# A change to a kernel

A Trainium2 kernel in raw Bass. Each change is traced through the code before it is run; then its result is given, and at the end why.

## The inputs

From the reference program:

~~~python
kernel_name = 'mk_lm_tower_d1_tok_ids1024_r4_4f51e9'
~~~

The reference program's inputs, by name, type and shape:

~~~text
x: int32 [8, 256]
L0_tok_level_emb: float32 [32, 256]
L0_attn_Wq: float32 [256, 256]
L0_attn_bq: float32 [256]
L0_attn_Wk: float32 [256, 256]
L0_attn_bk: float32 [256]
L0_attn_Wv: float32 [256, 256]
L0_attn_bv: float32 [256]
L0_attn_Wo: float32 [256, 256]
L0_attn_bo: float32 [256]
L0_attn_Er: float32 [512, 16]
L0_ffn_norm1_w: float32 [256]
L0_ffn_norm2_w: float32 [256]
L0_ffn_wq: float32 [256, 256]
L0_ffn_wk: float32 [256, 256]
L0_ffn_wv: float32 [256, 256]
L0_ffn_wo: float32 [256, 256]
L0_ffn_router_w: float32 [256, 8]
L0_ffn_sh_gate: float32 [256, 512]
L0_ffn_sh_up: float32 [256, 512]
L0_ffn_sh_down: float32 [512, 256]
L0_ffn_e_gate: float32 [8, 256, 512]
L0_ffn_e_up: float32 [8, 256, 512]
L0_ffn_e_down: float32 [8, 512, 256]
~~~

## The kernel

This version passes the check below. Parts that the changes do not touch are left out, as marked.

~~~python
import concourse.bass as bass
from concourse import mybir
from contextlib import ExitStack
F32 = mybir.dt.float32
F32R = mybir.dt.float32r
BF16 = mybir.dt.bfloat16
I32 = mybir.dt.int32
U32 = mybir.dt.uint32
ALU = mybir.AluOpType
ACT = mybir.ActivationFunctionType
AX = mybir.AxisListType
B, S, D = 8, 256, 256
T = B * S
H, DK = 16, 16
L = 32
E, F = 8, 512
P = 128
NT = T // P
DC = D // P
FC = F // P
# ... lines 21 to 28 stand in the diff
BP = 2
NPAIR = B // BP
QI = 16
STEPS = P // QI
COLS = BP * H * QI
PADV = 32
RB = 3
# ... lines 36 to 43 stand in the diff
    return [str(i) for i in range(n)]
def first(i):
    return isinstance(i, int) and i == 0
class Chain:
    def __init__(self, eng, sem):
        self.eng, self.sem, self.base, self.k, self.trip, self.per = eng, sem, 0, 0, None, 0
    def enter(self, trip, per):
        self.base, self.k, self.trip, self.per = self.base + self.k, 0, trip, per
    def leave(self, trips):
        assert self.k == self.per, self.k
        self.base, self.k, self.trip = self.base + trips * self.per, 0, None
    def __call__(self, ins, apart=None):
# ... lines 56 to 61 left out
def build_program(nc, a, outs):
    ctx = ExitStack()
    with ctx:
        def sem(name):
            return ctx.enter_context(nc.semaphore(name))
        def kept(name, shape, dt):
            return ctx.enter_context(nc.sbuf_tensor(name, shape, dt))
        g = Shared()
        g.sem = sem
        g.ps = ctx.enter_context(nc.psum_tensor("ps", [P, 8, 512], F32))
# ... lines 72 to 84 stand in the diff
        g.SG, g.SU = kept("SG", [P, DC, F], F32), kept("SU", [P, DC, F], F32)
        g.SD = kept("SD", [P, FC, D], F32)
        g.s_sw, g.s_zd = sem("shared_w"), sem("zeroed")
        g.s_ld = [sem("fa_load" + n) for n in names(RB)]
        with ExitStack() as mid:
            g.A = mid.enter_context(nc.sbuf_tensor("arena", [P, ARENA], F32))
            g.QK = g.A[0:KP + 1, 0:QK_WORDS].bitcast(BF16).rearrange("p (r k h t) -> p r k h t", r=RB, k=2, h=H)
            g.OT = mid.enter_context(nc.sbuf_tensor("OT", [P, NT, NG, P], F32))
            with ExitStack() as low:
                def lo(name, shape, dt):
                    return low.enter_context(nc.sbuf_tensor(name, shape, dt))
# ... lines 96 to 108 left out
def split(eng, do, src, rest, rest2, out):
    do(eng.tensor_copy(out[0], src))
    do(eng.tensor_tensor(rest, src, out[0], ALU.subtract))
    do(eng.tensor_copy(out[1], rest))
    do(eng.tensor_tensor(rest2, rest, out[1], ALU.subtract))
# ... lines 114 to 120 stand in the diff
    with ExitStack() as c:
        def sb(n, sh, dt):
            return c.enter_context(nc.sbuf_tensor("t_" + n, sh, dt))
        tok, tokf = sb("tok", [B, S], I32), sb("tokf", [B, S], F32)
        acc, Dl, nD, rD, zer, lev = (sb(n, [B, S], F32) for n in ("acc", "Dl", "nD", "rD", "zer", "lev"))
        sel, lvl = sb("sel", [B, B, L3], F32), sb("lvl", [L3, 1], F32)
        emb, xt, bo = sb("emb", [L, D], F32), sb("xt", [L, D], F32), sb("bo", [L, D], F32)
# ... lines 128 to 134 stand in the diff
        qkT = sb("qkT", [KP, 2, H, L], BF16)
        er, e1, e2 = sb("er", [P, 4, DK], F32), sb("e1", [P, 4, DK], F32), sb("e2", [P, 4, DK], F32)
# ... lines 137 to 142 left out
        with nc.Block() as block:
            @block.sync
            def _(sp):
                sp.dma_start(emb[:], a["emb"]).then_inc(s_in[1], 16)
                sp.dma_start(g.identF[:], a["ident"]).then_inc(s_in[4], 16)
                sp.dma_start(tok[:], a["x"]).then_inc(s_in[0], 16)
# ... lines 149 to 157 stand in the diff
            def _(act):
                for n, w in enumerate((a["WqT"], a["WkT"], a["WvT"])):
                    act.dma_start(W[:, n], w).then_inc(s_in[2], 16)
                act.dma_start(bias[:], a["bias"]).then_inc(s_in[6], 16)
                act.dma_start(bo[:], a["bo"]).then_inc(s_in[6], 16)
                copy = lambda out, in_: nc.scalar.activation(out, in_, ACT.Copy)
# ... lines 164 to 172 left out
            def _(pool):
                G = nc.gpsimd
# ... lines 175 to 177 left out
                G.tensor_tensor(mv[:, 3:4], mv[:, 2:3], half[:], ALU.pow).then_inc(s_rs, 1)
                pool.wait_ge(s_in[3], 16)
                split(G, do, er[:], e1[:], e2[:], [x[:] for x in eparts])
# ... lines 181 to 187 stand in the diff
                split(G, do, rr[:], rr1[:], rr2[:], [rparts[:, n] for n in range(3)])
# ... lines 189 to 271 left out
def level_attention(nc, g):
    sem, ps = g.sem, g.ps
    (s_evac, s_mx, s_tr, s_m, s_qp, s_qb, s_ap, s_ab, s_vp, s_vs, s_pv, s_ot, s_ms, s_apart) = (
        sem("la_" + n) for n in ("evac halfmax turned max q_made q_kept a_made a_kept "
                                 "v_made v_kept pv out init apart").split())
    s_built, s_ready, s_exp = ([sem("la_" + n + k) for k in names(2)] for n in ("built", "ready", "exp"))
    NS = 2 * STEPS
    UN = H // 2
    FIRST = ((6, 7), (2, 3))
    with ExitStack() as c:
        def sb(n, sh, dt):
            return c.enter_context(nc.sbuf_tensor("la_" + n, sh, dt))
# ... lines 284 to 290 stand in the diff
        SA, SM = (rows[:, VW + k * COLS:VW + (k + 1) * COLS].bitcast(BF16).rearrange("p (n c) -> p n c", n=2) for k in range(2))
# ... lines 292 to 295 left out
        with nc.Block() as block:
# ... lines 297 to 302 left out
            def _(pe):
                mm = nc.tensor.matmul
                def make_unit(pair, half, u, made, banks=(6, 7), kept=None):
                    kept = made + 1 if kept is None else kept
# ... lines 307 to 463 left out
GT = 2
GN = NT // GT
GC = GT * P
# ... lines 467 to 471 left out
        for grp in range(NG):
# ... lines 473 to 493 left out
    rows = g.ps[:, 0:GT].rearrange("p k (h d) -> p (k h) d", d=PADV)
# ... lines 495 to 500 left out
def head_buffers(g, c, nc, tag):
    def sb(n, sh):
        return c.enter_context(nc.sbuf_tensor(tag + n, sh, F32))
    s = Shared()
    s.OTs, s.AT, s.ATT, s.rec = sb("OTs", [P, GT, NG, P]), sb("AT", [P, GT, D]), sb("ATT", [P, DC, GC]), sb("rec", [P, GT * H])
    s.ots, s.rows, s.recip, s.at, s.att, s.attc = (g.sem(tag + n) for n in ("ots", "rows", "recip", "at", "att", "attc"))
    return s
def project(nc, g, a):
    sem, ps = g.sem, g.ps
# ... lines 510 to 515 stand in the diff
        s = head_buffers(g, c, nc, "pj_")
        st, mv, half = sb("st", [P, GT, 6], F32), sb("mv", [P, GT, 8], F32), sb("half", [P, GT], F32)
        hn, hT = sb("hn", [P, GT, D], F32), sb("hT", [P, DC, GC], F32)
# ... lines 519 to 525 stand in the diff
            def _(sp):
# ... lines 527 to 550 stand in the diff
                pool.wait_ge(s_half, 1)
                def powers(t):
                    pool.wait_ge(s_var, t + 1)
                    nc.gpsimd.tensor_tensor(mv[:, :, 3], mv[:, :, 2], half[:], ALU.pow).then_inc(s_rs, 1)
                    pool.wait_ge(s_ms, t + 1)
# ... lines 556 to 564 stand in the diff
                for n in range(2):
                    low(GN - 1, n)
            @block.tensor
            def _(pe):
                mm = nc.tensor.matmul
# ... lines 570 to 604 left out
                def trip(t, ahead):
                    if ahead:
                        pe_turn_rows(nc, pe, g, s, t + 2)
                    output(t + 1)
                    turn_normed(t)
                    if ahead:
                        pe_turn_att(nc, pe, g, s, t + 2)
                    for n in range(2):
                        query_key(t, n)
                    value(t)
# ... lines 615 to 622 left out
            def _(act):
                def copy(out, in_):
                    return nc.scalar.activation(out, in_, ACT.Copy)
                def residual(i):
                    act.wait_ge(s_h, i + 1)
                    copy(g.HS[:, bass.ds(i * GT, GT)], ps[:, 3].rearrange("p (k d) -> p k d", d=D)).then_inc(s_hs, 1)
                def turned(i):
                    act.wait_ge(s_ht, i + 1)
# ... lines 631 to 641 stand in the diff
                copy(hT[0:1, 0, 0:1], g.identF[0:1, 0:1]).then_inc(s_vk, 1)
# ... lines 643 to 646 left out
                def trip(t, ahead):
                    residual(t + 1)
                    turned(t)
                    if ahead:
                        act_keep_att(nc, act, g, s, t + 2, s_h)
                    for n in range(2):
                        high(t, n)
# ... lines 654 to 660 stand in the diff
                for n in range(2):
                    high(GN - 1, n)
# ... lines 663 to 666 left out
            def _(dve):
                V = nc.vector
# ... lines 669 to 675 stand in the diff
                        do(V.bn_stats(st[:, k], g.HS[:, bass.ds(i * GT + k, 1)].rearrange("p o d -> p (o d)")), s_apart)
                        do(V.bn_aggr(mv[:, k, 0:2], st[:, k]))
                    V.tensor_scalar(mv[:, :, 2], mv[:, :, 1], LN_EPS, None, ALU.add).then_inc(s_var, 1)
                def layer_norm(i):
                    dve.wait_ge(s_rs, i + 1)
                    do(V.tensor_tensor(mv[:, :, 6], mv[:, :, 3], mv[:, :, 3], ALU.mult))
# ... lines 682 to 688 stand in the diff
                    dve.wait_ge(s_r2, i + 1)
# ... lines 690 to 699 stand in the diff
                    dve_divide_heads(nc, dve, g, s, i)
# ... lines 701 to 705 left out
                def trip(t, ahead, fetch):
                    if ahead:
                        dve_divide_heads(nc, dve, g, s, t + 2)
                    if fetch:
                        dve_fetch_sums(nc, dve, g, s, t + 3)
                    moments(t + 1)
                    layer_norm(t + 1)
# ... lines 713 to 730 stand in the diff
        sem("fa_" + n) for n in "scores max turned minus row less exp pv out values pad".split())
    s_ld, QK = g.s_ld, g.QK
    HP = H // 2
# ... lines 734 to 740 stand in the diff
        m = sb("m", [P, 2, H, 2], BF16)
# ... lines 742 to 745 left out
        with nc.Block() as block:
            @block.sync
            def _(sp):
                for b in range(RB, B):
                    sp.wait_ge(s_lg, (b - RB + 1) * HP)
                    load_packed(g, sp, b, b % RB)
            @block.tensor
# ... lines 753 to 768 stand in the diff
                    nc.tensor.transpose(MX, m[:, b % 2, hh * H // 2:(hh + 1) * H // 2].rearrange("p h f -> p (h f)"), g.identB[:]).then_inc(s_mt, 1)
                def less_max(x):
                    b, hp = divmod(x, HP)
# ... lines 772 to 776 left out
                    if x >= 2:
                        pe.wait_ge(s_exp, x - 1)
                    for k in range(2):
                        h = 2 * hp + k
                        for jh in range(2):
# ... lines 782 to 812 stand in the diff
                do(nc.gpsimd.memset(Vs[:, :, :, :, DK:PADV], 0.0))
# ... lines 814 to 822 left out
            def _(act):
# ... lines 824 to 838 left out
                for x in range(PAIRS):
                    act.wait_ge(s_lg, x + 1)
                    y = x // 2
                    if x % 2 == 0 and y >= 2:
                        act.wait_ge(s_pv, y - 1)
                    nc.scalar.activation(PT[:, y % 2, 2 * (x % 2):2 * (x % 2) + 2], ps[:, 2 + 2 * (x % 2):4 + 2 * (x % 2)].rearrange("p k (j i) -> p k j i", j=2),
# ... lines 845 to 851 stand in the diff
# ... lines 852 to 856 left out
def route(nc, g, a):
    sem, ps = g.sem, g.ps
    (s_in, s_h, s_x2, s_var, s_r2, s_hn, s_ht, s_htc, s_h2, s_lg, s_lgk, s_dv, s_half, s_kept, s_apart) = (
        sem("rt_" + n) for n in "in h x2 var r2 hn ht htc h2 logits lkept dve half kept apart".split())
    with ExitStack() as c:
        def sb(n, sh, dt):
            return c.enter_context(nc.sbuf_tensor("rt_" + n, sh, dt))
        s = head_buffers(g, c, nc, "rt_")
        st, mv, half = sb("st", [P, GT, 6], F32), sb("mv", [P, GT, 6], F32), sb("half", [P, GT], F32)
        X2, hn, hT = sb("X2", [P, GT, D], F32), sb("hn", [P, GT, D], F32), sb("hT", [P, DC, GC], F32)
        w2, W, rw = sb("w2", [P, D], F32), sb("W", [P, DC, D], F32), sb("rw", [P, DC, E], F32)
        with nc.Block() as block:
# ... lines 869 to 876 left out
            def _(pool):
                nc.gpsimd.memset(half[:], -0.5).then_inc(s_half, 1)
                pool.wait_ge(s_half, 1)
                with pool.Fori(0, GN) as t:
# ... lines 881 to 887 stand in the diff
# ... lines 888 to 914 left out
                def trip(t, ahead):
                    if ahead:
                        pe_turn_rows(nc, pe, g, s, t + 2)
                    output(t + 1)
                    turn_normed(t)
                    if ahead:
                        pe_turn_att(nc, pe, g, s, t + 2)
                    logits(t)
# ... lines 923 to 943 left out
            def _(dve):
                V = nc.vector
                do = Chain(dve, s_dv)
                def moments(i):
# ... lines 948 to 954 stand in the diff
                        do(V.bn_aggr(mv[:, k, 0:2], st[:, k]))
# ... lines 956 to 978 left out
                def trip(t, ahead, fetch):
                    if ahead:
                        dve_divide_heads(nc, dve, g, s, t + 2)
                    if fetch:
                        dve_fetch_sums(nc, dve, g, s, t + 3)
                    moments(t + 1)
                    rms_norm(t + 1)
                    keep_logits(t)
# ... lines 987 to 993 left out
def experts(nc, g, a, outs):
# ... lines 995 to 1008 stand in the diff
            return c.enter_context(nc.sbuf_tensor("ex_" + n, sh, dt))
        WG, WU, WD = sb("WG", [P, E, DC, F], F32), sb("WU", [P, E, DC, F], F32), sb("WD", [P, E, FC, D], F32)
        SG, SU, SD = g.SG, g.SU, g.SD
# ... lines 1012 to 1032 stand in the diff
                        sp.dma_start(o[:, e], a[i][e].rearrange("(c p) f -> p c f", p=P)).then_inc(s_w, 16)
# ... lines 1034 to 1055 stand in the diff
                for t in range(NT):
# ... lines 1057 to 1070 stand in the diff
                def up(tg, fs):
# ... lines 1072 to 1079 left out
                def down(tg):
# ... lines 1081 to 1146 left out
            def _(act):
# ... lines 1148 to 1158 left out
                def rows_gate(s, n):
                    act.wait_ge(s_xT, s + 1)
                    A(xT[:, n], ps[:, 6, 0:D].rearrange("p (c i) -> p c i", c=DC), ACT.Copy).then_inc(s_xTc, 1)
                    act.wait_ge(s_g, s + 1)
                    A(sl[:, n], ps[:, n], ACT.Silu).then_inc(s_si, 1)
                rows_gate(0, 0)
# ... lines 1165 to 1173 stand in the diff
                do = Chain(dve, s_dv)
                def acc(tg):
# ... lines 1176 to 1183 stand in the diff
                def largest(f):
                    for t in range(f * NT // FC, (f + 1) * NT // FC):
                        do(V.max(v8[:, t], g.LG[:, t]))
                        do(V.max_index(ix[:, t], v8[:, t], g.LG[:, t]))
# ... lines 1188 to 1194 stand in the diff
                    V.memset(ones[:], 1.0).then_inc(s_m, 1)
# ... lines 1196 to 1202 left out
                    V.tensor_tensor(ed[:], p[:, :, 2], p[:, :, 1], ALU.subtract).then_inc(s_dd, 1)
                    dve.wait_ge(s_ee, 1)
# ... lines 1205 to 1210 stand in the diff
                    do(V.tensor_tensor_scan(flat(run), flat(tot), zer[:], 0.0, ALU.add, ALU.add))
# ... lines 1212 to 1222 left out
                    for n in range(2):
# ... lines 1224 to 1234 stand in the diff
                        dve.wait_ge(s_sil, n + 1)
                        if tg:
                            dve.wait_ge(s_y, tg)
# ... lines 1238 to 1245 left out
                def hidden(s, n):
                    dve.wait_ge(s_u, s + 1)
                    dve.wait_ge(s_si, s + 1)
                    V.tensor_tensor(hd[:, n], ps[:, 2 + n], sl[:, n], ALU.mult).then_inc(s_h, 1)
# ... lines 1250 to 1276 stand in the diff
    from concourse.bass_utils import run_bass_kernel_spmd
    def given(name):
        return np.asarray(inputs[name])
    def rows(w):
        return np.ascontiguousarray(w.reshape(DC, P, -1).transpose(1, 0, 2))
    sel = np.zeros((B, B, L3), np.float32)
    sel[np.arange(B), np.arange(B)] = 1
# ... lines 1284 to 1290 stand in the diff
        ident=np.eye(P, dtype=np.float32), bo=np.ascontiguousarray(np.broadcast_to(given("L0_attn_bo"), (L, D))),
        bias=np.ascontiguousarray(np.broadcast_to(np.stack([given("L0_attn_b" + k) for k in "qkv"]), (L, 3, D))),
        w1=np.ascontiguousarray(np.broadcast_to(given("L0_ffn_norm1_w"), (P, D))),
# ... lines 1294 to 1297 left out
        rw=rows(given("L0_ffn_router_w")),
# ... lines 1299 to 1305 stand in the diff
~~~

## The check

Each version is built for the chip and then run in the instruction-level simulator with its race detector on. The run must end, and the outputs must be finite and agree with the reference within bounds. A version can fail by a data race, a semaphore race, a deadlock, NaN or inf, wrong values, a read of memory that it has not written, or a refusal by the build. The simulator fills memory that was never written with NaN and refuses most reads of bytes that still belong to an earlier tile.

## Change 1, to the kernel above

~~~diff
--- before.py
+++ after.py
@@ -21,8 +21,8 @@
 QK_SCALE = 1.0 / DK ** 0.5
 EMB_SCALE = 0.15
 LN_EPS, RMS_EPS = 1e-5, 1e-6
-LEFT = (0, 0, 1, 0, 2, 1)
-RIGHT = (0, 1, 0, 2, 0, 1)
+LEFT = (0, 1, 2, 0, 1, 0)
+RIGHT = (0, 0, 0, 1, 1, 2)
 SLOTS = len(LEFT)
 KP = SLOTS * DK
 L3 = 3 * L
@@ -36,8 +36,9 @@
 ARENA = 4 * H * S
 QK_WORDS = RB * H * S
 SLOTS_X = (2 * T + E * (P - 1)) // P
-RING = 4
 NG = H // 4
+PAY = 4
+DX = D + PAY
 class Shared:
     pass
 def names(n):
@@ -72,13 +73,12 @@
         g.identF = kept("identF", [P, P], F32)
         g.identB = kept("identB", [P, P], BF16)
         g.negIB = kept("negIB", [P, P], BF16)
-        g.xs = nc.dram_tensor("expert_in", [SLOTS_X * P, D], F32, kind="Internal").ap()
-        g.ys = nc.dram_tensor("expert_out", [SLOTS_X * P, D], F32, kind="Internal").ap()
+        g.xs = nc.dram_tensor("expert_in", [SLOTS_X * P, DX], F32, kind="Internal").ap()
         g.qd = nc.dram_tensor("qk_parts", [2, B, 3, D, S], BF16, kind="Internal").ap()
         g.HS = kept("HS", [P, NT, D], F32)
         g.V2 = kept("V2", [P, NT, H, DK], F32)
         g.H2T = g.V2[:].rearrange("p t h d -> p (t h d)").rearrange("p (c t) -> p c t", c=DC)
-        g.XS = kept("XS", [P, NT, D], F32)
+        g.XS = kept("XS", [P, NT, DX], F32)
         g.pick = kept("pick", [P, 2, NT, E], F32)
         g.share = kept("share", [P, NT, 2], F32)
         g.LG = kept("LG", [P, NT, E], F32)
@@ -114,7 +114,7 @@
     do(eng.tensor_copy(out[2], rest2))
 def tables(nc, g, a):
     sem, ps = g.sem, g.ps
-    s_in = [sem("in_" + n) for n in ("tok", "tab", "w", "er", "id", "wo", "bias")]
+    s_in = [sem("in_" + n) for n in ("tok", "tab", "w", "er", "id", "wo", "bias", "dump")]
     s_dve, s_act, s_pool = sem("tab_dve"), sem("tab_act"), sem("tab_pool")
     s_lv, s_lvp, s_ln, s_xt, s_xtc, s_proj, s_sp, s_qkT, s_qkTc, s_ac, s_er, s_erT, s_idb, s_rs, s_zero = (
         sem("tab_" + n) for n in "levels levelsB norm xT xTc proj split qkT qkTc ac er erT idb rstd zero".split())
@@ -128,7 +128,8 @@
         st, mv, half = sb("st", [L, 6], F32), sb("mv", [L, 4], F32), sb("half", [L, 1], F32)
         xT = sb("xT", [P, DC, L], F32)
         W = g.A[:, 0:3 * DC * D].rearrange("p (n c d) -> p n c d", n=3, c=DC)
-        zfill = g.SG[:].rearrange("p c f -> p (c f)")[:, 0:3 * D]
+        zfill = g.SG[:].rearrange("p c f -> p (c f)")[:, 0:3 * DX]
+        dump = sb("dump", [P, 3], F32)
         bias, tab, r1, r2 = (g.A[0:L, (6 + 3 * k) * D:(9 + 3 * k) * D].rearrange("p (n d) -> p n d", n=3) for k in range(4))
         parts = [sb("part" + i, [L, 3, D], BF16) for i in names(3)]
         KT = sb("KT", [L, H, KP], BF16)
@@ -149,9 +150,10 @@
                 sp.dma_start(sel[:], a["sel"]).then_inc(s_in[0], 16)
                 sp.dma_start(lvl[:], a["lvl"]).then_inc(s_in[0], 16)
                 sp.dma_start(er[:], a["er"]).then_inc(s_in[3], 16)
+                sp.dma_start(dump[:], a["dump"]).then_inc(s_in[7], 16)
                 sp.dma_start(g.WoT[:], a["WoT"]).then_inc(s_in[5], 16)
                 sp.wait_ge(s_zero, 1)
-                sp.dma_start(g.xs.rearrange("(n p r) d -> p n (r d)", r=3, p=P), zfill.unsqueeze(1).to_broadcast([P, SLOTS_X // 3, 3 * D])
+                sp.dma_start(g.xs.rearrange("(n p r) d -> p n (r d)", r=3, p=P), zfill.unsqueeze(1).to_broadcast([P, SLOTS_X // 3, 3 * DX])
                              ).then_inc(g.s_zd, 16)
                 sp.wait_ge(s_in[5], 16)
             @block.scalar
@@ -181,7 +183,9 @@
                 for n in range(SLOTS):
                     do(G.tensor_copy(EP[:, :, n], eparts[RIGHT[n]][:]))
                 G.memset(half[:], -0.5).then_inc(s_er, 1)
-                G.memset(zfill, 0.0).then_inc(s_zero, 1)
+                do(G.memset(zfill, 0.0))
+                pool.wait_ge(s_in[7], 16)
+                G.tensor_copy(zfill.rearrange("p (r d) -> p r d", r=3)[:, :, D], dump[:]).then_inc(s_zero, 1)
                 pool.wait_ge(s_in[6], 32)
                 pool.wait_ge(s_ln, 2)
                 do(G.tensor_tensor(rr[:], emb[:], bo[:], ALU.add))
@@ -284,7 +288,7 @@
         def flat(x, pattern):
             return x[:].rearrange(pattern)
         QB = flat(g.V2, "p t h d -> p (t h d)").bitcast(BF16)[0:KP].rearrange("p (f b h i) -> p f b h i", f=2, b=BP, h=H)
-        AQ = flat(g.XS, "p t d -> p (t d)").bitcast(BF16)[0:L3].rearrange("p (f b h i) -> p f b h i", f=2, b=BP, h=H)
+        AQ = flat(g.XS, "p t d -> p (t d)")[:, 0:NT * D].bitcast(BF16)[0:L3].rearrange("p (f b h i) -> p f b h i", f=2, b=BP, h=H)
         rows = flat(g.HS, "p t d -> p (t d)")
         VW = BP * 2 * H * PADV
         Vs = rows[:, 0:VW].rearrange("p (b j h d) -> p b j h d", b=BP, j=2, h=H)
@@ -510,6 +514,7 @@
     (s_h, s_hs, s_var, s_rs, s_x, s_ms, s_r2, s_hn, s_ht, s_htc, s_moved, s_v, s_vk, s_dv, s_half, s_apart) = (
         sem("pj_" + n) for n in "h hs var rs x ms r2 hn ht htc moved v vkept dve half apart".split())
     s_q, s_hi, s_r1, s_mi, s_lo = ([sem("pj_" + n + k) for k in "qk"] for n in ("made_", "high_", "rest_", "mid_", "low_"))
+    s_st = [sem("pj_stored" + n) for n in names(2)]
     with ExitStack() as c:
         def sb(n, sh, dt):
             return c.enter_context(nc.sbuf_tensor("pj_" + n, sh, dt))
@@ -519,7 +524,7 @@
         w1 = sb("w1", [P, D], F32)
         W = sb("W", [P, 3, DC, D], F32)
         r1 = sb("r1", [P, 2, DC * GC], F32)
-        parts = sb("parts", [P, 2, 3, DC * GC], BF16)
+        parts = g.A[:, QK_WORDS:QK_WORDS + 6 * DC * GC].bitcast(BF16).rearrange("p (r k a x) -> p r k a x", r=2, k=2, a=3)
         qd = g.qd.rearrange("k b a (m p) t -> k p b (a m) t", p=P)
         with nc.Block() as block:
             @block.sync
@@ -527,24 +532,14 @@
                 sp.dma_start(w1[:], a["w1"]).then_inc(s_moved, 16)
                 for n, w in enumerate((a["wq"], a["wk"], a["wv"])):
                     sp.dma_start(W[:, n], w).then_inc(s_moved, 16)
-                def store(t):
+                def store(t, r):
                     for k in range(2):
                         sp.wait_ge(s_lo[k], t + 1)
-                        sp.dma_start(qd[k, :, bass.ds(t, 1)], parts[:, k].rearrange("p a (m t) -> p (a m) t", m=DC).unsqueeze(1)).then_inc(s_moved, 16)
-                for t in range(2):
-                    store(t)
-                for b in range(RB):
-                    sp.wait_ge(s_moved, 64 + (b + 2) * 32)
-                    if b == 0:
-                        load_packed(g, sp, 0, 0)
-                        store(2)
-                    elif b == 1:
-                        load_packed(g, sp, 1, 1)
-                        store(3)
-                load_packed(g, sp, 2, 2)
-                with sp.Fori(4, GN) as t:
-                    store(t)
-                sp.wait_ge(s_moved, 64 + GN * 32)
+                        sp.dma_start(qd[k, :, bass.ds(t, 1)], parts[:, r, k].rearrange("p a (m t) -> p (a m) t", m=DC).unsqueeze(1)).then_inc(s_st[r], 16)
+                for t in range(GN):
+                    store(t, t % 2)
+                for r in range(2):
+                    sp.wait_ge(s_st[r], GN // 2 * 32)
             @block.gpsimd
             def _(pool):
                 nc.gpsimd.memset(half[:], -0.5).then_inc(s_half, 1)
@@ -556,9 +551,9 @@
                     nc.gpsimd.tensor_tensor(mv[:, :, 5], mv[:, :, 4], half[:], ALU.pow).then_inc(s_r2, 1)
                 def low(i, n):
                     pool.wait_ge(s_mi[n], i + 1)
-                    nc.gpsimd.tensor_tensor(parts[:, n, 2], r1[:, n], parts[:, n, 1], ALU.subtract).then_inc(s_lo[n], 1)
+                    nc.gpsimd.tensor_tensor(parts[:, i % 2, n, 2], r1[:, n], parts[:, i % 2, n, 1], ALU.subtract).then_inc(s_lo[n], 1)
                 powers(0)
-                with pool.Fori(0, GN - 1) as t:
+                for t in range(GN - 1):
                     powers(t + 1)
                     for n in range(2):
                         low(t, n)
@@ -631,11 +626,12 @@
                     copy(hT[:], ps[:, 4].rearrange("p (c t) -> p c t", c=DC)).then_inc(s_htc, 1)
                 def high(i, n):
                     act.wait_ge(s_q[n], i + 1)
-                    act.wait_ge(s_moved, i * 32 + 64)
-                    copy(parts[:, n, 0], ps[:, 5 + n]).then_inc(s_hi[n], 1)
+                    if i >= 2:
+                        act.wait_ge(s_st[i % 2], i // 2 * 32)
+                    copy(parts[:, i % 2, n, 0], ps[:, 5 + n]).then_inc(s_hi[n], 1)
                 def mid(i, n):
                     act.wait_ge(s_r1[n], i + 2)
-                    copy(parts[:, n, 1], r1[:, n]).then_inc(s_mi[n], 1)
+                    copy(parts[:, i % 2, n, 1], r1[:, n]).then_inc(s_mi[n], 1)
                 def value(i):
                     act.wait_ge(s_v, i + 1)
                     copy(g.V2[:, bass.ds(i * GT, GT)], ps[:, 7].rearrange("p (k h d) -> p k h d", h=H, d=DK)).then_inc(s_vk, 1)
@@ -654,7 +650,9 @@
                     mid(t, 0)
                     value(t)
                     mid(t, 1)
-                with act.Fori(0, GN - 2) as t:
+                    if 2 <= t < 2 + RB:
+                        load_packed(g, act, t - 2, t - 2)
+                for t in range(GN - 2):
                     trip(t, True)
                 trip(GN - 2, False)
                 turned(GN - 1)
@@ -669,7 +667,9 @@
                 do = Chain(dve, s_dv)
                 def rest(i, n):
                     dve.wait_ge(s_hi[n], i + 1)
-                    V.tensor_tensor(r1[:, n], ps[:, 5 + n], parts[:, n, 0], ALU.subtract).then_inc(s_r1[n], 1)
+                    if i:
+                        dve.wait_ge(s_lo[n], i)
+                    V.tensor_tensor(r1[:, n], ps[:, 5 + n], parts[:, i % 2, n, 0], ALU.subtract).then_inc(s_r1[n], 1)
                 def moments(i):
                     dve.wait_ge(s_hs, i + 1)
                     for k in range(GT):
@@ -682,7 +682,7 @@
                     do(V.tensor_tensor(mv[:, :, 6], mv[:, :, 6], mv[:, :, 1], ALU.mult))
                     V.tensor_scalar(mv[:, :, 4], mv[:, :, 6], RMS_EPS, None, ALU.add).then_inc(s_ms, 1)
                     for k in range(GT):
-                        V.tensor_scalar(g.XS[:, bass.ds(i * GT + k, 1)], g.HS[:, bass.ds(i * GT + k, 1)], mv[:, k, 0:1], mv[:, k, 3:4],
+                        V.tensor_scalar(g.XS[:, bass.ds(i * GT + k, 1), 0:D], g.HS[:, bass.ds(i * GT + k, 1)], mv[:, k, 0:1], mv[:, k, 3:4],
                                         ALU.subtract, ALU.mult).then_inc(s_x, 1)
                 def rms_norm(i):
                     dve.wait_ge(s_x, i * GT + GT)
@@ -690,10 +690,10 @@
                     if not first(i):
                         dve.wait_ge(s_ht, i)
                     for k in range(GT):
-                        V.scalar_tensor_tensor(hn[:, k:k + 1], g.XS[:, bass.ds(i * GT + k, 1)], mv[:, k, 5:6], w1[:].unsqueeze(1),
+                        V.scalar_tensor_tensor(hn[:, k:k + 1], g.XS[:, bass.ds(i * GT + k, 1), 0:D], mv[:, k, 5:6], w1[:].unsqueeze(1),
                                                ALU.mult, ALU.mult).then_inc(s_hn, 1)
                 for n in range(2):
-                    V.memset(parts[0:1, n, 0, 0:1], 0.0).then_inc(s_r1[n], 1)
+                    V.memset(r1[0:1, n, 0:1], 0.0).then_inc(s_r1[n], 1)
                     dve.wait_ge(s_r1[n], 1)
                 dve_fetch_sums(nc, dve, g, s, 0)
                 for i in range(2):
@@ -713,18 +713,19 @@
                     rest(t, 0)
                     rms_norm(t + 1)
                     rest(t, 1)
-                with dve.Fori(0, GN - 3) as t:
-                    do.enter(t, 2 + 2 * GT)
+                for t in range(GN - 3):
                     trip(t, True, True)
-                do.leave(GN - 3)
                 trip(GN - 3, True, False)
                 trip(GN - 2, False, False)
                 for n in range(2):
                     rest(GN - 1, n)
-def load_packed(g, sp, b, ring):
-    for k, side in enumerate((LEFT, RIGHT)):
-        for n in range(SLOTS):
-            sp.dma_start(g.QK[n * DK:(n + 1) * DK, ring, k], g.qd[k, b, side[n]].rearrange("(d h) t -> d h t", h=H)).then_inc(g.s_ld[ring], 16)
+def load_packed(g, eng, b, ring):
+    rows = lambda k, a, n: g.qd[k, b, a:a + n].rearrange("a (d h) t -> (a d) h t", h=H)
+    for at, n in ((0, 3), (3, 2), (5, 1)):
+        to = slice(at * DK, (at + n) * DK)
+        eng.dma_start(g.QK[to, ring, 0], rows(0, 0, n)).then_inc(g.s_ld[ring], 16)
+        same = g.qd[1, b, RIGHT[at]:RIGHT[at] + 1].rearrange("a (d h) t -> a d (h t)", h=H).to_broadcast([n, DK, H * S])
+        eng.dma_start(g.QK[to, ring, 1], same).then_inc(g.s_ld[ring], 16)
 def full_attention(nc, g):
     sem, ps = g.sem, g.ps
     (s_sc, s_max, s_mt, s_mtc, s_row, s_lg, s_exp, s_pv, s_ot, s_vs, s_pad) = (
@@ -734,7 +735,7 @@
     PAIRS = B * HP
     HALF = HP // 2
     LEAD = HP
-    LOADED = 2 * SLOTS * 16
+    LOADED = 2 * 3 * 16
     with ExitStack() as c:
         def sb(n, sh, dt):
             return c.enter_context(nc.sbuf_tensor("fa_" + n, sh, dt))
@@ -753,16 +754,15 @@
             def _(pe):
                 mm = nc.tensor.matmul
                 def scores(x):
-                    b, hp = divmod(x, HP)
-                    if hp == 0:
+                    b, h = divmod(x, H)
+                    if h == 0:
                         pe.wait_ge(s_ld[b % RB], (b // RB + 1) * LOADED)
-                    for h in (2 * hp, 2 * hp + 1):
-                        if b * H + h >= 2:
-                            pe.wait_ge(s_max, b * H + h - 1)
-                        for half in range(2):
-                            last = mm(ps[:, h % 2, half * S:(half + 1) * S], QK[0:KP, b % RB, 0, h, half * P:(half + 1) * P], QK[0:KP, b % RB, 1, h],
-                                      start=True, stop=True)
-                        last.then_inc(s_sc, 1)
+                    if x >= 2:
+                        pe.wait_ge(s_max, x - 1)
+                    for half in range(2):
+                        last = mm(ps[:, h % 2, half * S:(half + 1) * S], QK[0:KP, b % RB, 0, h, half * P:(half + 1) * P], QK[0:KP, b % RB, 1, h],
+                                  start=True, stop=True)
+                    last.then_inc(s_sc, 1)
                 def turn_max(q):
                     b, hh = divmod(q, 2)
                     pe.wait_ge(s_max, (q + 1) * H // 2)
@@ -782,31 +782,36 @@
                             last = mm(ps[:, 2 + 2 * (x % 2) + k, jh * S:(jh + 1) * S], QK[:, b % RB, 1, h, jh * P:(jh + 1) * P], QK[:, b % RB, 0, h],
                                       start=True, stop=True)
                     last.then_inc(s_lg, 1)
-                def weigh(y):
+                def weigh(y, jhs):
                     b, grp = divmod(y, NG)
-                    if grp == 0:
-                        pe.wait_ge(s_vs, b + 1)
-                    pe.wait_ge(s_exp, 2 * y + 2)
-                    if y % 2 == 0 and y:
-                        pe.wait_ge(s_ot, y // 2)
-                    for jh in range(2):
+                    if jhs[0] == 0:
+                        if grp == 0:
+                            pe.wait_ge(s_vs, b + 1)
+                        pe.wait_ge(s_exp, 2 * y + 2)
+                        if y % 2 == 0 and y:
+                            pe.wait_ge(s_ot, y // 2)
+                    for jh in jhs:
                         for k in range(4):
                             last = mm(ps[32 * k:32 * k + PADV, 6, (y % 2) * S:(y % 2 + 1) * S],
                                       Vs[:, b % 2, jh, 4 * grp + k], PT[:, y % 2, k, jh], start=jh == 0, stop=jh == 1, skip_group_check=True)
-                    last.then_inc(s_pv, 1)
-                for x in range(LEAD):
+                    if jhs[-1] == 1:
+                        last.then_inc(s_pv, 1)
+                for x in range(2 * LEAD):
                     scores(x)
-                    if x == HALF:
+                    if x == H // 2 + 1:
                         turn_max(0)
                 for x in range(PAIRS):
+                    ahead = 2 * (x + LEAD)
+                    if ahead < B * H:
+                        scores(ahead)
                     less_max(x)
-                    if x + LEAD < PAIRS:
-                        scores(x + LEAD)
+                    if ahead < B * H:
+                        scores(ahead + 1)
                     if x % HALF == 0 and x // HALF + 1 < 2 * B:
                         turn_max(x // HALF + 1)
-                    if x % 2 == 0 and x:
-                        weigh(x // 2 - 1)
-                weigh(PAIRS // 2 - 1)
+                    if x >= 2:
+                        weigh(x // 2 - 1, (x % 2,))
+                weigh(PAIRS // 2 - 1, (0, 1))
             @block.gpsimd
             def _(pool):
                 do = Chain(pool, s_pad)
@@ -845,7 +850,7 @@
                                          ACT.Exp, scale=QK_SCALE).then_inc(s_exp, 1)
                     if x % HALF == 0 and x // HALF + 1 < 2 * B:
                         max_row(x // HALF + 1)
-                    if x % 4 == 0 and x:
+                    if x % 4 == 1 and x >= 5:
                         keep_out(x // 4 - 1)
                 keep_out(PAIRS // 4 - 1)
             @block.vector
@@ -881,7 +886,7 @@
                     pool.wait_ge(s_var, t + 1)
                     nc.gpsimd.tensor_tensor(mv[:, :, 4], mv[:, :, 3], half[:], ALU.pow).then_inc(s_r2, 1)
                     pool.wait_ge(s_hn, t * GT + GT)
-                    nc.gpsimd.tensor_copy(g.XS[:, bass.ds(t * GT, GT)], hn[:]).then_inc(s_kept, 1)
+                    nc.gpsimd.tensor_copy(g.XS[:, bass.ds(t * GT, GT), 0:D], hn[:]).then_inc(s_kept, 1)
             @block.tensor
             def _(pe):
                 mm = nc.tensor.matmul
@@ -948,7 +953,7 @@
                     dve.wait_ge(s_h, i + 1)
                     if not first(i):
                         dve.wait_ge(s_hn, i * GT)
-                    V.tensor_tensor(X2[:], ps[:, 3].rearrange("p (k d) -> p k d", d=D), g.XS[:, bass.ds(i * GT, GT)], ALU.add).then_inc(s_x2, 1)
+                    V.tensor_tensor(X2[:], ps[:, 3].rearrange("p (k d) -> p k d", d=D), g.XS[:, bass.ds(i * GT, GT), 0:D], ALU.add).then_inc(s_x2, 1)
                     dve.wait_ge(s_x2, i + 1)
                     for k in range(GT):
                         do(V.bn_stats(st[:, k], X2[:, k]), s_apart)
@@ -995,14 +1000,12 @@
     sem, ps = g.sem, g.ps
     (s_hid, s_sil, s_act_, s_y, s_acc, s_out, s_c, s_m, s_cnt, s_dv, s_pos, s_sc) = (
         sem("ex_" + n) for n in "hidden silu act y acc out consts member count dve places scattered".split())
-    (s_xT, s_xTc, s_g, s_u, s_si, s_h, s_hT, s_hTc, s_yd, s_yk, s_fin) = (
-        sem("slot_" + n) for n in "xT xTc gate up silu hid hidT hidTc down ykept sum".split())
+    (s_xT, s_xTc, s_g, s_u, s_si, s_h, s_hT, s_hTc, s_yd, s_yk, s_pay, s_apart) = (
+        sem("slot_" + n) for n in "xT xTc gate up silu hid hidT hidTc down ykept payload apart".split())
     s_d, s_e, s_dd, s_ee = (sem("top_" + n) for n in "diff exp diff2 exp2".split())
     s_w = sem("ex_w")
     s_x = [sem("slot_x" + n) for n in names(2)]
-    s_yst = [sem("slot_stored" + n) for n in names(2)]
-    s_ga = [sem("pick" + n) for n in names(RING)]
-    s_o = [sem("out" + n) for n in names(2)]
+    s_add = [sem("slot_added" + n) for n in names(2)]
     NS = SLOTS_X
     with ExitStack() as c:
         def sb(n, sh, dt):
@@ -1012,21 +1015,21 @@
         sil, hidS = sb("sil", [P, 2, 512], F32), sb("hidS", [P, FC, 512], F32)
         v8, ix, es = sb("v8", [P, NT, E], F32), sb("ix", [P, NT, E], U32), sb("es", [P, NT, E], F32)
         fx, p, ed, iota = sb("fx", [P, NT, 2], F32), sb("p", [P, NT, 4], F32), sb("ed", [P, NT], F32), sb("iota", [P, E], F32)
-        before, ones, place, tile_no = sb("before", [P, P], F32), sb("ones", [P, P], BF16), sb("place", [P, E, NT], F32), sb("tile_no", [1, NS, E], F32)
+        before, ones, place, tile_no = sb("before", [P, P], F32), sb("ones", [P, P], BF16), sb("place", [P, E, NT], F32), sb("tile_no", [P, NS, E], F32)
         befB, mem = sb("befB", [P, P], BF16), sb("mem", [P, E, NT], BF16)
         tot, run, cnt, base = sb("tot", [P, E, NT], F32), sb("run", [P, E, NT], F32), sb("cnt", [P, E], F32), sb("base", [P, E], F32)
         zer, tl, incl, cmp_ = sb("zer", [P, E * NT], F32), sb("tl", [P, E], F32), sb("incl", [P, E], F32), sb("cmp", [P, E, NT], F32)
         pos, pp, pf, pidx = sb("pos", [P, E, NT], F32), sb("pp", [P, NT, E], F32), sb("pf", [P, 2, NT], F32), sb("pidx", [P, 2, NT], U32)
-        ce, ef, eid = sb("ce", [1, NS, E], F32), sb("ef", [1, NS], F32), sb("eid", [1, NS], I32)
-        XR, xT = sb("XR", [P, 2, D], F32), sb("xT", [P, 2, DC, P], F32)
+        ce, ef, eo, eid = sb("ce", [P, NS, E], F32), sb("ef", [P, NS], F32), sb("eo", [1, NS], F32), sb("eid", [1, NS], I32)
+        ids = sb("ids", [P, NT], F32)
+        XR, xT = sb("XR", [P, 2, DX], F32), sb("xT", [P, 2, DC, P], F32)
         sl, hd, hT, Y = sb("sl", [P, 2, F], F32), sb("hd", [P, 2, F], F32), sb("hT", [P, 2, FC, P], F32), sb("Y", [P, 2, D], F32)
-        O = sb("O", [P, 2, D], F32)
-        G = hidS[:].rearrange("p r (n d) -> p r n d", n=2)
-        ov = outs.rearrange("(t p) d -> t p d", p=P)
+        part, wt, row, to = sb("part", [P, 2, 2], F32), sb("wt", [P, 2], F32), sb("row", [P, 2], F32), sb("to", [P, 2], U32)
+        ov = outs[0:T].rearrange("(t p) d -> p t d", p=P)
         with nc.Block() as block:
             @block.sync
             def _(sp):
-                for o, i in ((before, "before"), (place, "place"), (tile_no, "tile_no"), (iota, "iota")):
+                for o, i in ((before, "before"), (place, "place"), (tile_no, "tile_no"), (iota, "iota"), (ids, "ids")):
                     sp.dma_start(o[:], a[i]).then_inc(s_c, 16)
                 for e in range(E):
                     for o, i in ((WG, "e_gate"), (WU, "e_up"), (WD, "e_down")):
@@ -1034,22 +1037,17 @@
                 sp.wait_ge(s_sc, NT * 2 * 16)
                 for n in range(2):
                     sp.dma_start(XR[:, n], g.xs[n * P:(n + 1) * P]).then_inc(s_x[n], 16)
+                for tg in range(4):
+                    sp.wait_ge(s_acc, tg + 1)
+                    sp.dma_start(ov[:, 4 * tg:4 * tg + 4], g.HS[:, 4 * tg:4 * tg + 4]).then_inc(s_out, 16)
                 def load_slot(s, n):
                     sp.wait_ge(s_xT, s - 1)
+                    sp.wait_ge(s_pay, s - 1)
                     sp.dma_start(XR[:, n], g.xs[bass.ds(s * P, P)]).then_inc(s_x[n], 16)
-                def store_slot(s, n):
-                    sp.wait_ge(s_yk, s + 2)
-                    sp.dma_start(g.ys[bass.ds(s * P, P)], Y[:, n]).then_inc(s_yst[n], 16)
                 load_slot(2, 0)
                 with sp.Fori(0, NS // 2 - 1) as t:
                     load_slot(2 * t + 3, 1)
-                    store_slot(2 * t, 0)
                     load_slot(2 * t + 4, 0)
-                    store_slot(2 * t + 1, 1)
-                for k in range(NS - 3, NS):
-                    store_slot(k, k % 2)
-                for n in range(2):
-                    sp.wait_ge(s_o[n], NT // 2 * 16)
             @block.gpsimd
             def _(pool):
                 pool.wait_ge(s_pos, 1)
@@ -1057,14 +1055,20 @@
                     for n in range(2):
                         nc.gpsimd.indirect_dma_start(out=g.xs, out_offset=bass.IndirectOffsetOnAxis(ap=pidx[:, n, t:t + 1], axis=0),
                                                      in_=g.XS[:, t], in_offset=None).then_inc(s_sc, 16)
+                def add_slot(s, n, before):
+                    if not first(s):
+                        pool.wait_ge(s_add[1 - n], before)
+                    pool.wait_ge(s_yk, s + 2)
+                    pool.sem_inc(s_apart)
+                    nc.gpsimd.indirect_dma_start(out=outs, out_offset=bass.IndirectOffsetOnAxis(ap=to[:, n:n + 1], axis=0),
+                                                 in_=Y[:, n], in_offset=None, compute_op=ALU.add).then_inc(s_add[n], 16)
+                pool.wait_ge(s_out, 64)
+                add_slot(0, 0, 0)
+                with pool.Fori(0, NS // 2) as t:
+                    add_slot(2 * t + 1, 1, t * 16 + 16)
+                    add_slot(2 * t + 2, 0, t * 16 + 16)
                 for n in range(2):
-                    pool.wait_ge(s_yst[n], (NS - n + 1) // 2 * 16 + 16)
-                for t in range(NT):
-                    if t >= RING:
-                        pool.wait_ge(s_fin, 2 * (t - RING + 1))
-                    for n in range(2):
-                        nc.gpsimd.indirect_dma_start(out=G[:, t % RING, n], out_offset=None, in_=g.ys,
-                                                     in_offset=bass.IndirectOffsetOnAxis(ap=pidx[:, n, t:t + 1], axis=0)).then_inc(s_ga[t % RING], 16)
+                    pool.wait_ge(s_add[n], (NS + 1 - n) // 2 * 16)
             @block.tensor
             def _(pe):
                 mm = nc.tensor.matmul
@@ -1165,9 +1169,6 @@
                 with act.Fori(0, NS // 2) as t:
                     rows_gate(2 * t + 1, 1)
                     rows_gate(2 * t + 2, 0)
-                for t in range(NT):
-                    act.wait_ge(s_fin, 2 * t + 2)
-                    act.dma_start(ov[t], O[:, t % 2]).then_inc(s_o[t % 2], 16)
             @block.vector
             def _(dve):
                 V = nc.vector
@@ -1176,8 +1177,6 @@
                     dve.wait_ge(s_y, tg + 1)
                     V.tensor_tensor(g.HS[:, 4 * tg:4 * tg + 4], ps[:, 4:6].rearrange("p a (k d) -> p (a k) d", d=D),
                                     g.HS[:, 4 * tg:4 * tg + 4], ALU.add).then_inc(s_acc, 1)
-                for n in range(2):
-                    V.memset(Y[0:1, n, 0:1], 0.0).then_inc(s_yst[n], 16)
                 V.memset(sl[0:1, 0, 0:1], 0.0).then_inc(s_yk, 1)
                 flat = lambda x: x[:].rearrange("p e t -> p (e t)")
                 per_e = lambda x: x[:].unsqueeze(2).to_broadcast([P, E, NT])
@@ -1188,7 +1187,7 @@
                 def picks():
                     V.tensor_tensor(es[:], v8[:], v8[:, :, 0:1].to_broadcast([P, NT, E]), ALU.subtract).then_inc(s_d, 1)
                     do(V.tensor_copy(fx[:], ix[:, :, 0:2]))
-                    dve.wait_ge(s_c, 64)
+                    dve.wait_ge(s_c, 80)
                     for n in range(2):
                         do(V.tensor_tensor(g.pick[:, n], iota[:].unsqueeze(1).to_broadcast([P, NT, E]),
                                            fx[:, :, n:n + 1].to_broadcast([P, NT, E]), ALU.is_equal))
@@ -1205,6 +1204,9 @@
                     do(V.tensor_scalar(p[:, :, 3], ed[:], 1.0, None, ALU.add))
                     do(V.reciprocal(g.share[:, :, 0], p[:, :, 3]))
                     do(V.tensor_tensor(g.share[:, :, 1], g.share[:, :, 0], ed[:], ALU.mult))
+                    do(V.tensor_copy(g.XS[:, :, D], ids[:]))
+                    do(V.tensor_copy(g.XS[:, :, D + 1], fx[:, :, 0]))
+                    do(V.tensor_copy(g.XS[:, :, D + 2:D + 4], g.share[:]))
                 def places():
                     dve.wait_ge(s_cnt, 1)
                     do(V.tensor_copy(flat(tot), ps[:, 7, P:2 * P]))
@@ -1224,11 +1226,11 @@
                         do(V.tensor_tensor(pp[:], pos[:].rearrange("p e t -> p t e"), g.pick[:, n], ALU.mult))
                         do(V.reduce_sum(pf[:, n], pp[:], AX.X))
                     V.tensor_copy(pidx[:], pf[:]).then_inc(s_pos, 1)
-                    do(V.tensor_tensor(ce[:], tile_no[:], incl[0:1].unsqueeze(1).to_broadcast([1, NS, E]), ALU.is_ge))
+                    do(V.tensor_tensor(ce[:], tile_no[:], incl[:].unsqueeze(1).to_broadcast([P, NS, E]), ALU.is_ge))
                     do(V.reduce_sum(ef[:], ce[:], AX.X))
                     do(V.tensor_scalar(ef[:], ef[:], float(E - 1), None, ALU.min))
-                    do(V.tensor_scalar(ef[:], ef[:], float(DC * F), None, ALU.mult))
-                    V.tensor_copy(eid[:], ef[:]).then_inc(s_pos, 1)
+                    do(V.tensor_scalar(eo[:], ef[0:1], float(DC * F), None, ALU.mult))
+                    V.tensor_copy(eid[:], eo[:]).then_inc(s_pos, 1)
                 for tg in range(4):
                     for f in range(FC):
                         n = tg * FC + f
@@ -1250,27 +1252,40 @@
                 def keep_turned(s, n):
                     dve.wait_ge(s_hT, s + 1)
                     V.tensor_copy(hT[:, n].rearrange("p f i -> p (f i)"), ps[:, 4]).then_inc(s_hTc, 1)
-                def keep_y(s, n, stored):
+                def payload(s, n, loaded):
+                    dve.wait_ge(s_x[n], loaded)
+                    own = ef[:, bass.ds(s, 1)]
+                    V.scalar_tensor_tensor(part[:, n, 0:1], XR[:, n, D + 1:D + 2], own, XR[:, n, D + 2:D + 3], ALU.is_equal, ALU.mult)
+                    do(V.scalar_tensor_tensor(part[:, n, 1:2], XR[:, n, D + 1:D + 2], own, XR[:, n, D + 3:D + 4], ALU.not_equal, ALU.mult))
+                    V.tensor_copy(row[:, n:n + 1], XR[:, n, D:D + 1]).then_inc(s_pay, 1)
+                    do(V.tensor_tensor(wt[:, n:n + 1], part[:, n, 0:1], part[:, n, 1:2], ALU.add))
+                def keep_y(s, n, added):
+                    if not first(added):
+                        dve.wait_ge(s_add[n], added)
+                    do(V.tensor_copy(to[:, n:n + 1], row[:, n:n + 1]))
                     dve.wait_ge(s_yd, s + 1)
-                    dve.wait_ge(s_yst[n], stored)
-                    V.tensor_copy(Y[:, n], ps[:, 5, 0:D]).then_inc(s_yk, 1)
+                    V.tensor_scalar(Y[:, n], ps[:, 5, 0:D], wt[:, n:n + 1], None, ALU.mult).then_inc(s_yk, 1)
                 hidden(0, 0)
-                with dve.Fori(0, NS // 2) as t:
+                payload(0, 0, 16)
+                payload(1, 1, 16)
+                def trip(t, more):
                     keep_turned(2 * t, 0)
                     hidden(2 * t + 1, 1)
-                    keep_y(2 * t, 0, t * 16 + 16)
+                    keep_y(2 * t, 0, t * 16)
+                    payload(2 * t + 2, 0, t * 16 + 32)
                     keep_turned(2 * t + 1, 1)
                     hidden(2 * t + 2, 0)
-                    keep_y(2 * t + 1, 1, t * 16 + 16)
+                    keep_y(2 * t + 1, 1, t * 16)
+                    if more:
+                        payload(2 * t + 3, 1, t * 16 + 32)
+                trip(0, True)
+                with dve.Fori(1, NS // 2 - 1) as t:
+                    do.enter(t - 1, 6)
+                    trip(t, True)
+                do.leave(NS // 2 - 2)
+                trip(NS // 2 - 1, False)
                 keep_turned(NS - 1, 0)
-                keep_y(NS - 1, 0, NS // 2 * 16 + 16)
-                for t in range(NT):
-                    dve.wait_ge(s_ga[t % RING], (t // RING + 1) * 32)
-                    if t >= 2:
-                        dve.wait_ge(s_o[t % 2], t // 2 * 16)
-                    V.scalar_tensor_tensor(O[:, t % 2], G[:, t % RING, 0], g.share[:, t, 0:1], g.HS[:, t], ALU.mult, ALU.add).then_inc(s_fin, 1)
-                    dve.wait_ge(s_fin, 2 * t + 1)
-                    V.scalar_tensor_tensor(O[:, t % 2], G[:, t % RING, 1], g.share[:, t, 1:2], O[:, t % 2], ALU.mult, ALU.add).then_inc(s_fin, 1)
+                keep_y(NS - 1, 0, NS // 2 * 16)
 def kernel(**inputs):
     import numpy as np
     import concourse.bacc as bacc
@@ -1284,7 +1299,9 @@
     arrays = dict(
         before=np.triu(np.ones((P, P), np.float32), 1),
         place=np.ascontiguousarray(np.broadcast_to(P * np.arange(NT, dtype=np.float32), (P, E, NT))),
-        tile_no=np.repeat(np.arange(SLOTS_X, dtype=np.float32), E).reshape(1, SLOTS_X, E),
+        tile_no=np.ascontiguousarray(np.broadcast_to(np.repeat(np.arange(SLOTS_X, dtype=np.float32), E).reshape(1, SLOTS_X, E), (P, SLOTS_X, E))),
+        ids=np.arange(T, dtype=np.float32).reshape(NT, P).T.copy(),
+        dump=(T + np.arange(3 * P, dtype=np.float32) % P).reshape(P, 3).copy(),
         x=given("x"), sel=sel, lvl=(np.arange(L3) % L).astype(np.float32)[:, None].copy(),
         iota=np.ascontiguousarray(np.broadcast_to(np.arange(E, dtype=np.float32), (P, E))),
         er=np.ascontiguousarray(given("L0_attn_Er")[::-1].reshape(4, P, DK).transpose(1, 0, 2)), emb=given("L0_tok_level_emb"),
@@ -1299,7 +1316,7 @@
         **{k: given("L0_ffn_" + k) for k in ("sh_gate", "sh_up", "sh_down", "e_gate", "e_up", "e_down")})
     nc = bacc.Bacc("TRN2", target_bir_lowering=False, num_devices=1)
     aps = {n: nc.dram_tensor("in_" + n, v.shape, mybir.dt.from_np(v.dtype), kind="ExternalInput").ap() for n, v in arrays.items()}
-    out = nc.dram_tensor("out", [T, D], F32, kind="ExternalOutput").ap()
+    out = nc.dram_tensor("out", [T + P, D], F32, kind="ExternalOutput").ap()
     build_program(nc, aps, out)
     r = run_bass_kernel_spmd(nc, [{"in_" + n: v for n, v in arrays.items()}], core_ids=[0])
-    return r.results[0]["out"].reshape(B, S, D)
+    return r.results[0]["out"][:T].reshape(B, S, D)
~~~

### Trace

1. Hunks in order.
- Constants: `LEFT`/`RIGHT` permuted; `RING` dropped; `PAY`=4, `DX`=260.
- Shared buffers: `g.ys` removed; `g.xs` and `g.XS` widened.
- tables: `dump` goes into column D of `zfill`; new `s_in[7]`.
- level_attention: `AQ` takes the first 4096 words of `XS`.
- project: `parts` moves to the arena, doubled by parity; `s_st[2]`; loops unrolled; first loads issued from the scalar queue; `r1` guarded by `s_lo`.
- `load_packed`: six DMAs, `LOADED`=96.
- full_attention: scores per head, `weigh` split by jh, `keep_out` one trip later.
- route: slices `XS` to 0:D.
- experts: payload columns, weighted `Y`, accumulate scatter into `outs` of T+P rows. Host arrays follow.

2. Arena. `ARENA`=4·16·256=16384 words; `QK_WORDS`=12288. `parts` takes 6·2·256=3072 words, 6144 bf16, and 2·2·3·512=6144. It ends at 15360, so it neither overlaps the QK ring nor leaves the arena.

3. Are the slots still paired correctly? The left loads are parts 0..2, 0..1, 0, matching (0,1,2,0,1,0). The right loads broadcast `RIGHT[0]`=0, `RIGHT[3]`=1, `RIGHT[5]`=2 over 3, 2 and 1 groups, matching (0,0,0,1,1,2). `(a d)` merges, since D·S = 16·(H·S). For n=3 the broadcast source is [3,16,4096] and the destination [48,16,256]: 196608 elements each, in the same order. The shapes differ; whether the builder wants equal shapes is not shown. Each later destination dim stays inside a row, so partitions come from dim 0.

4. Project, trip 0: `high(0,n)` has no store wait and writes parity 0. `rest(0)` skips `s_lo`; `mid(0)` waits `s_r1`≥2, one from the `r1` memset and one from `rest`. Trip 2: `high` waits `s_st[0]`≥32, both DMAs of store 0. Can a later DMA fill that count? Store 2 needs `s_lo`≥3, which needs `high(2)`, so it cannot. Trip 7 waits `s_st[1]`≥96 for stores 1, 3, 5. The final waits are 128 = 4·32.

5. Is `r1` overwritten while Pool reads it? `rest(i)` waits `s_lo[n]`≥i, and `low(i-1)` follows `mid(i-1)`. Cycle test: Pool runs `low(t-1)` before `powers(t+1)`, while DVE trip t waits for `powers(t+1)` first. `low(t-1)` needs `mid(t-1)`, which needs `rest(t-1)`, already issued by DVE. No cycle.

6. The early loads for b=0,1,2 sit in trips 2,3,4, after `high` waited for 32, 32 and 64. Those cover stores 0, 1, 2, so the DRAM reads follow landed writes. Each ring receives 6·16=96 and `scores` waits (b//3+1)·96. For b=3 the load waits `s_lg`≥8, after the last read of batch 0.

7. Scores: 16 are issued up front. `turn_max(0)` after x=9 needs `s_max`≥8; scores 0..7 are out. At x=0 scores 16 and 17 bracket `less_max(0)`, and `turn_max(1)` needs 16, available. At x=8 score 32 needs `s_max`≥31, with no dependence on a later turn. `less_max(4)` needs the second half's row, turned at x=0. Score 48 comes at x=16, when load 3 is possible. The last ahead index is 126 at x=55, with 127 beside it.

8. `weigh`: x=2 does y=0 jh=0, x=3 does jh=1 and raises `s_pv`. The Trainium skill's PSUM page says a starting matmul clears the written bits of its whole bank over the quadrants it writes. Does another start hit bank 6 between the halves? `scores` uses banks 0-1 and `less_max` banks 2-5; `turn_max` runs only at x%4==0, before that trip's jh=0. Nothing falls between. `PT` reuse at x=4 waits `s_pv`≥1, raised at PE x=3.

9. `keep_out(0)` runs at Act x=5, where `weigh(1)` finishes at PE x=5. `weigh(2)` at x=6 waits `s_ot`≥1. At the end, x=61 keeps 14, `weigh(30)` at x=62 needs 15, and the tail keeps 15. This closes without a cycle or a bank conflict.

10. Payload. SLOTS_X=(4096+1016)//128=39. The zero fill puts row 384n+3p+r at T+(3p+r)%128, so any 128-row tile holds distinct dump rows. 3·DX=780 fits `SG`'s 1024. `do(memset)` and `s_in[7]` precede the column copy. `XS` columns 256..259 are written before `s_pos`; `ids` is covered by `s_c`≥80. Widened `ef` reads `incl` on all partitions; `incl` is declared [P,E], its producer is left out.

11. Weight: column D+1 equal to the tile's expert selects share 0, otherwise share 1. Padding has shares 0 and x 0, so `Y` is 0. Within a real tile each token appears once, meeting the unique-index rule for accumulate scatters.

12. DVE slots. `payload(0)` and `payload(1)` wait for 16; `payload(2t+2)` waits 16t+32, and t=18 gives 320=20 even loads. `load_slot(s)` waits `s_pay`≥s-1; the row copy is last of the `XR` reads, and VectorE is FIFO. `part[0]` has no increment of its own, but the wait is on the later `part[1]` in that FIFO. `row` is rewritten only after `keep_y` copied it through `do`. Chain count: 2·(1+2)=6, with 17 middle trips, as `leave(NS // 2 - 2)` states.

13. `to` and `Y`: `keep_y(2t)` waits `s_add[0]`≥16t, all earlier even adds; `keep_y(38)` waits 304=19·16. Adds are serial: slot 1 waits `s_add[0]`≥16, slot 2 waits `s_add[1]`≥16, slot 38 waits 304. The Trainium skill's DMA page requires waiting for an earlier access before an accumulate, and these are full counts. The base rows land first, by `pool.wait_ge(s_out, 64)`. Final counts are 320 and 304. `s_apart` is raised and never awaited.

14. Do the adds read unwritten memory? SP writes only `outs[0:T]`. Padding adds 0 to rows T..T+127, which no printed line initialises. If the output tensor starts as NaN, those rows stay NaN, or the read is refused. `[:T]` drops them from the result, and no real row has such an index. Whether an output buffer starts cleared is not shown; this remains open.

15. Weighing. Ring, PSUM, chain and accumulate counts all close, and removed `s_yst`, `s_fin`, `s_ga`, `s_o` have no printed user left. Semaphores go down by two. The riskiest access is the dump-row accumulate; `return r.results[0]["out"][:T]` keeps it out of the compared values, though not out of a strict memory check. The next risk is the differing DMA shapes. The forecast is a pass, with moderate confidence.

Verdict before the run: it passes the check (chance of passing: 64 in 100).

### Result

The version passed the check. It also gave the right result on a Trainium2 chip.

## Why change 1 passed

A near version failed with a semaphore race:

~~~text
SemaphoreRace: Activation (I-2505) waits for semaphore $161 pj_moved >= 96, which can be met by SP (I-2184) (incremented it to 80), SP (I-2186) (incremented it to 96) and also by SP (I-2188) (incremented it to 112), SP (I-2190) (incremented it to 128): on hardware the wait may pass after either.
~~~

From that version to this one:

~~~diff
--- before.py
+++ after.py
@@ -515,4 +515,5 @@
         sem("pj_" + n) for n in "h hs var rs x ms r2 hn ht htc moved v vkept dve half apart".split())
     s_q, s_hi, s_r1, s_mi, s_lo = ([sem("pj_" + n + k) for k in "qk"] for n in ("made_", "high_", "rest_", "mid_", "low_"))
+    s_st = [sem("pj_stored" + n) for n in names(2)]
     with ExitStack() as c:
         def sb(n, sh, dt):
@@ -535,8 +536,9 @@
                     for k in range(2):
                         sp.wait_ge(s_lo[k], t + 1)
-                        sp.dma_start(qd[k, :, bass.ds(t, 1)], parts[:, r, k].rearrange("p a (m t) -> p (a m) t", m=DC).unsqueeze(1)).then_inc(s_moved, 16)
+                        sp.dma_start(qd[k, :, bass.ds(t, 1)], parts[:, r, k].rearrange("p a (m t) -> p (a m) t", m=DC).unsqueeze(1)).then_inc(s_st[r], 16)
                 for t in range(GN):
                     store(t, t % 2)
-                sp.wait_ge(s_moved, 64 + GN * 32)
+                for r in range(2):
+                    sp.wait_ge(s_st[r], GN // 2 * 32)
             @block.gpsimd
             def _(pool):
@@ -626,5 +628,5 @@
                     act.wait_ge(s_q[n], i + 1)
                     if i >= 2:
-                        act.wait_ge(s_moved, (i - 1) * 32 + 64)
+                        act.wait_ge(s_st[i % 2], i // 2 * 32)
                     copy(parts[:, i % 2, n, 0], ps[:, 5 + n]).then_inc(s_hi[n], 1)
                 def mid(i, n):
@@ -666,4 +668,6 @@
                 def rest(i, n):
                     dve.wait_ge(s_hi[n], i + 1)
+                    if i:
+                        dve.wait_ge(s_lo[n], i)
                     V.tensor_tensor(r1[:, n], ps[:, 5 + n], parts[:, i % 2, n, 0], ALU.subtract).then_inc(s_r1[n], 1)
                 def moments(i):
~~~

The easiest place to break is reuse of the two `parts` slots in project. SP may run one store ahead: store 1 waits only for `s_lo[k]` at 2, so its two DMAs can be in flight beside store 0's.

The near version counted every store on `s_moved`. The four weight loads give 64, store 0 brings 80 and 96, and store 1 brings 112 and 128. `high(2)` waited `(i - 1) * 32 + 64`, which is 96. The message names these same four increments and says the wait may pass after either pair.

The Trainium skill's DMA page supplies the rule: a DMA's 16 comes as separate engine completions. Part of store 1's count can therefore stand in for store 0's missing part, and Act would overwrite slot 0 while it is still being read.

Here the DMAs end in `.then_inc(s_st[r], 16)` and Act runs `act.wait_ge(s_st[i % 2], i // 2 * 32)`. For i=2 that is 32 on `s_st[0]`. The next increment of `s_st[0]` is store 2's, which needs `low(2)` and so `high(2)`. Nothing else can fill the count. At i=7 the wait is 96, exactly stores 1, 3 and 5.

The same diff also adds `dve.wait_ge(s_lo[n], i)` in `rest`, which keeps `r1` until Pool's `low(i-1)` has read it (step 5). The message does not report that hazard, and this wait is not what removes the race on `pj_moved`.

The trace in hindsight. The forecast was right. Step 4 decided it, by asking whether a later DMA can fill the count on `s_st[0]`; step 13 applies similar counting to `s_add`.

Step 15 ranked the dump-row accumulate as riskiest, while the near version's failure lies at the waits of step 4. The result settles two doubts: the builder accepts the broadcast loads whose shapes differ (step 3), and the rows past T did no harm in the check or in the chip run (step 14). Steps 7, 9 and 10 rest partly on left-out lines: the max row, `keep_out`, and the producer of `incl`.

To carry over. When a buffer is split into slots so that a second DMA can be in flight, check that every increment which a slot's reuse wait does not count is ordered after that wait or after the increments it counted; a semaphore per slot, whose next DMA depends on that wait, is one way.
